# A change to a kernel

A Trainium2 kernel in raw Bass. Each change is traced through the code before it is run; then its result is given, and at the end why.

## The inputs

From the reference program:

~~~python
kernel_name = 'mk_gnn_ffn_d1_gnn_r16_8a17b1'
~~~

The reference program's inputs, by name, type and shape:

~~~text
x: float32 [6250, 256]
src: int32 [100000]
dst: int32 [100000]
L0_gnn_W_in: float32 [256, 256]
L0_gnn_b_in: float32 [256]
L0_gnn_Wl: float32 [4, 256, 256]
L0_gnn_bl: float32 [4, 256]
L0_gnn_Wg: float32 [4, 256, 256]
L0_gnn_bg: float32 [4, 256]
L0_gnn_gamma: float32 [4, 256]
L0_gnn_beta: float32 [4, 256]
L0_ffn_Wr: float32 [256, 8]
L0_ffn_br: float32 [8]
L0_ffn_W1: float32 [8, 256, 512]
L0_ffn_b1: float32 [8, 512]
L0_ffn_W2: float32 [8, 512, 256]
L0_ffn_b2: float32 [8, 256]
L0_ffn_gamma: float32 [256]
L0_ffn_beta: float32 [256]
~~~

## The kernel

This version passes the check below. Parts that the changes do not touch are left out, as marked.

~~~python
import concourse.bass as bass
from concourse import mybir
from contextlib import ExitStack
F32 = mybir.dt.float32
F16 = mybir.dt.float16
BF16 = mybir.dt.bfloat16
F8 = mybir.dt.float8e4
I32 = mybir.dt.int32
I16 = mybir.dt.int16
U32 = mybir.dt.uint32
U16 = mybir.dt.uint16
U8 = mybir.dt.uint8
ALU = mybir.AluOpType
ACT = mybir.ActivationFunctionType
AX = mybir.AxisListType.X
ds = bass.ds
P = 128
N = 6250
NE = 100000
D = 256
KC = D // P
T = -(-N // P)
LAST = N - (T - 1) * P
NB = -(-NE // P)
CH = -(-NB // P)
WIN = 18
STEP_LO, STEP_HI = 13, 17
SLOTS = STEP_HI + WIN
PAIRS = T // 2
COLS = -(-NB // WIN) * WIN
PK = 5
LANES = 11
PARTS = -(-P // LANES)
WP = -(-T * LANES // 4) * 4
HALFP = WP // 2
FIELDS = -(-T // PK)
W = PK * P
HALF = W // 2
MG = 4
MLOOP = (T - 1) // (2 * MG)
XT = 2 * MG
PLANES = 3
RING = 3
LOOP = (T - 1) // RING
LAYERS = 4
SEVEN = 7
XS = 4
assert T % SEVEN == 0
EX, FF, TOP = 8, 512, 2
FC = FF // P
PADDST = (T + 1) * P - P // 2 + 8
EPS = 1e-5
SPAN = 30000.0
ROWNORM = 16.0
CAPACITY = float(-(-N * 5 // (4 * EX)))
DIV = -(-2048 // LANES)
CONSTS = 13
SUP = RING
GR = LOOP + 1
ZSCALE = 1024.0
TINY = 1e-15
SCAN = 512
TURN_AT, PRODUCT_AT = 0, 8
GROUP = 4
STARTS = tuple(range(0, 48, GROUP)) + (47, 48)
WIDTHS = (GROUP,) * 11 + (3, 1, 1)
GROUPS = len(STARTS)
PAIRED = (0, 1) * 6 + (2, 1)
COLUMN = (0,) * 12 + (3, 0)
LOOPED = 5
FIRST_ORDER = (1, 2, 3, 4, 5, 0, 6)
PIECES = 32
FULLEST = 2040.0
BOUND_M, MEAN_M, CONTEXT_M = 30, 31, 36
PRODUCTS_AT = {"first": {4: 48, 20: "mean", 24: "context"}, "four": {4: 0, 14: 1, 24: 2, 34: 3},
               "three": {5: 0, 17: 1, 29: 2, 41: 3}, 12: {8: 44, 34: 45}, 13: {10: 46, 36: 47}}
def hold(eng, sem, value):
    eng.wait_ge(sem, value)
    eng.nop(nofuse=True)
class Steps:
    def __init__(self, eng, sem):
        self.eng, self.sem, self.base, self.k = eng, sem, 0, 0
    def at(self, base):
        self.base, self.k = base, 0
    def done(self, ins):
        ins.then_inc(self.sem, 1)
        self.k += 1
    def wait(self):
        self.eng.wait_ge(self.sem, self.base + self.k)
    def hold(self):
        hold(self.eng, self.sem, self.base + self.k)
def build(nc, x, src, dst, W_in, b_in, Wl, bl, Wg, bg, gamma, beta, Wr, br, W1, b1, W2, b2, fgamma, fbeta, out):
    assert all(e * DIV >> 11 == e // LANES for e in range(P)) and 2 * PARTS <= 24 and 2 * PAIRS == T - 1
    assert RING * LOOP == T - 1 and 2 * MG * MLOOP == T - 1 and NB <= 2 * 512 and FIELDS <= 10
    A = nc.dram_tensor("adjacency", [T, P, T, P // 4], I32).ap()
    AG = nc.dram_tensor("adjacency_general", [FIELDS * PK, PLANES, P, T + 1, P], BF16).ap()
    ctx = ExitStack()
    with ctx:
        def sb(name, shape, dt=F32):
            return ctx.enter_context(nc.sbuf_tensor(name, shape, dt))
        def sem(name):
            return ctx.enter_context(nc.semaphore(name))
        tab = sb("tab", [P, 2 * T, 2 * D], F16)
        tabf = tab[:, :, :].rearrange("p t f -> p (t f)").bitcast(F32)
        X = tabf[:, 0:T * D].rearrange("p (t f) -> p t f", f=D)
        H = tabf[:, T * D:].rearrange("p (t f) -> p t f", f=D)
# ... lines 107 to 113 left out
        def part(region, words, size):
            at[0] += words
            assert at[0] <= size
            return region[:, at[0] - words:at[0]]
        def scratch(words, place=None):
            return part(spare if place is None else place, words, T * D)
# ... lines 120 to 127 left out
        before = scratch(T)
# ... lines 129 to 132 left out
        SUPW = SUP * P
# ... lines 134 to 154 left out
        RW = 11200
        region = sb("region", [P, RW])
        at[0] = 0
        def work(*shape):
            words = 1
            for k in shape:
                words *= k
            return part(region, words, RW)
# ... lines 163 to 169 left out
        LW = 2 * LAYERS * KC * D + 2 * D
# ... lines 171 to 241 left out
        flag = sb("flag", [1, 1], I32)
        degp = sb("degp", [P, T])
        root = sb("root", [P, T])
        dinv = sb("dinv", [P, T])
        gmax = sb("gmax", [P, 2 * LAYERS])
        bound = sb("bound", [P, LAYERS])
        upscale = sb("upscale", [P, LAYERS])
        c_back = sb("c_back", [P, LAYERS * T])
        c_layer = sb("c_layer", [P, LAYERS])
        wbound = sb("wbound", [P, LAYERS + 1])
        s_scale = sb("s_scale", [P, 1])
        s_back = sb("s_back", [P, 1])
        wscale = sb("wscale", [P, LAYERS])
        c_write = sb("c_write", [P, LAYERS * T])
        nmax = sb("nmax", [P, 2])
        nstd = sb("nstd", [P, 1])
        mv_all = sb("mv_all", [P, T, 2])
        rstd_all = sb("rstd_all", [P, T])
        st = sb("st", [P, 6])
        mv = sb("mv", [P, 2])
        mv2 = sb("mv2", [P, 2])
        drel = [sb(f"drel{b}", [P, WIN], F16) for b in range(2)]
        xst = sb("xst", [P, 6])
        xmv = sb("xmv", [P, 2])
        xsd = sb("xsd", [P, 1])
        xrs = sb("xrs", [P, 1])
        xnb_bias = sb("xnb_bias", [P, 1])
        sd = sb("sd", [P, 1])
        rs = sb("rs", [P, 1])
        sd2 = sb("sd2", [P, 1])
        Wr_s = sb("Wr_s", [P, KC, EX])
        br_s = sb("br_s", [1, EX])
        mcol = sb("mcol", [P, KC])
        ra = sb("ra", [1, 12, EX])
        rscal = sb("rscal", [1, 3, 4])
        topi = sb("topi", [1, EX], U32)
        topw = sb("topw", [P, TOP])
        b1_s = sb("b1_s", [P, TOP, FC])
        fgam = sb("fgam", [P, D])
        fbet = sb("fbet", [P, D])
        bank = [ctx.enter_context(nc.psum_tensor(f"bank{i}", [P, 512], F32)) for i in range(8)]
        T3 = [bank[i][:, 0:D].rearrange("p (k n) -> p k n", k=KC) for i in range(8)]
        sums = [[bank[0], bank[1]], [bank[2], bank[3]], [bank[6], bank[7]]]
        def diag_of(t):
            return diag_s[:, t, :] if t < T // 2 else diag_more[:, t - T // 2, :]
        raw_set = sem("raw_set")
        edges_in = sem("edges_in")
        wts_in = sem("wts_in")
        x0_in = sem("x0_in")
        x_in = [sem(f"x_in{c}") for c in range(MLOOP)]
        const_set = sem("const_set")
        pool_step = sem("pool_step")
        dve_setup = sem("dve_setup")
        raw_cast = sem("raw_cast")
        edges_T = sem("edges_T")
        before_set = sem("before_set")
        starts_sum = sem("starts_sum")
        hot_ready = sem("hot_ready")
        drel_ready = sem("drel_ready")
        hot_d_ready = sem("hot_d_ready")
        hot_used = sem("hot_used")
        words_ready = sem("words_ready")
        masks_ready = sem("masks_ready")
        staged = sem("staged")
        a_written = [sem(f"a_written{h}") for h in range(2)]
        deg_done = sem("deg_done")
        bad_set = sem("bad_set")
        bad_sum = sem("bad_sum")
        flag_set = sem("flag_set")
        g_hot = sem("g_hot")
        g_used = sem("g_used")
        g_words = sem("g_words")
        g_masked = sem("g_masked")
        g_staged = sem("g_staged")
        g_written = sem("g_written")
        g_deg = sem("g_deg")
        norms_done = sem("norms_done")
        sqrt_asked = sem("sqrt_asked")
        sqrt_done = sem("sqrt_done")
        wsq_set = sem("wsq_set")
        scales_set = sem("scales_set")
        dve_x = sem("dve_x")
        xvar_ready = sem("xvar_ready")
        xstd_ready = sem("xstd_ready")
        xscale_ready = sem("xscale_ready")
        xn_ready = sem("xn_ready")
        xnT_done = sem("xnT_done")
        xnT_copied = sem("xnT_copied")
        in_mm = sem("in_mm")
        h0_ready = sem("h0_ready")
        h0_summed = sem("h0_summed")
        hi0_ready = sem("hi0_ready")
        tab_ready = sem("tab_ready")
        hsum_ready = sem("hsum_ready")
        dve_start = sem("dve_start")
        mean_done = sem("mean_done")
        mean_copied = sem("mean_copied")
        ctx_done = sem("ctx_done")
        a_in = [sem(f"a_in{c}") for c in range(T // SEVEN)]
        a_used = [sem(f"a_used{c}") for c in range(T // SEVEN - 1)]
        own_in = sem("own_in")
        diag_ready = sem("diag_ready")
        s_high = sem("s_high")
        s_low = sem("s_low")
        dve_big = sem("dve_big")
        big_set = sem("big_set")
        big_out = sem("big_out")
        plane_in = sem("plane_in")
        plane_used = sem("plane_used")
        agg_done = sem("agg_done")
        wl_in = sem("wl_in")
        wmax_set = sem("wmax_set")
        wsum_done = sem("wsum_done")
        wscale_set = sem("wscale_set")
        whi_done = sem("whi_done")
        wx_ready = sem("wx_ready")
        mm_done = sem("mm_done")
        dve_tile = sem("dve_tile")
        var_ready = sem("var_ready")
        std_ready = sem("std_ready")
        h_ready = sem("h_ready")
        hi_ready = sem("hi_ready")
        x2_in = [sem(f"x2_in{u}") for u in range(XS)]
        x1_ready = sem("x1_ready")
        dve_end = sem("dve_end")
        var2_ready = sem("var2_ready")
        std2_ready = sem("std2_ready")
        xsum = sem("xsum")
        xmean_done = sem("xmean_done")
        xmean_copied = sem("xmean_copied")
        logits_done = sem("logits_done")
        dve_route = sem("dve_route")
        exp_asked = sem("exp_asked")
        exp_done = sem("exp_done")
        top_ready = sem("top_ready")
        w_ready = sem("w_ready")
        w_spread = sem("w_spread")
        scan_in = [sem(f"scan_in{b}") for b in range(2)]
        scan_done = sem("scan_done")
        lim_set = sem("lim_set")
        lim_sum = sem("lim_sum")
        b1_in = sem("b1_in")
        off_set = sem("off_set")
        sel_ready = sem("sel_ready")
        g_scale_set = sem("g_scale_set")
        w1_in = [sem(f"w1_in{a}") for a in range(TOP)]
        b2_in = sem("b2_in")
        w2_in = sem("w2_in")
        w1_high = sem("w1_high")
        w1_split = sem("w1_split")
        w2_high = sem("w2_high")
        w2_split = sem("w2_split")
        ew_ready = sem("ew_ready")
        xf_ready = sem("xf_ready")
        xfT_done = sem("xfT_done")
        xfT_copied = sem("xfT_copied")
        xfT_split = sem("xfT_split")
        g_high = sem("g_high")
        g_split = sem("g_split")
        up_done = sem("up_done")
        gelu_done = sem("gelu_done")
        down_done = sem("down_done")
        y_taken = sem("y_taken")
        dve_ffn = sem("dve_ffn")
        fvar_ready = sem("fvar_ready")
        pool_ffn = sem("pool_ffn")
        frstd_ready = sem("frstd_ready")
        out_ready = sem("out_ready")
        out_out = [sem(f"out_out{u}") for u in range(RING)]
        block = ctx.enter_context(nc.Block())
        CX = 2
        CT = 6
        CE = 4
        CF = 8
        OUT_PER = [16 * (LOOP + 1), 16 * LOOP, 16 * LOOP]
        def spans(f):
            return f * PK, min(PK, T - f * PK)
        def looped_groups(eng, step, l, i0, i1):
            with eng.Fori(i0, i1) as i:
                for h in range(2):
                    step(l * GROUPS + (2 * i + h), l * T + (2 * GROUP * i + GROUP * h), 2 * i + h,
                         2 * GROUP * i + GROUP * h, h, GROUP, 0)
        def one_group(step, l, g):
            step(l * GROUPS + g, l * T + STARTS[g], g, STARTS[g], PAIRED[g], WIDTHS[g], COLUMN[g])
        def rows(t):
            return P if t < T - 1 else LAST
        def in_group(i):
            return min(SUP, T - i * SUP) if 0 <= i < GR else 0
        def tiles3(eng, step):
            with eng.Fori(0, LOOP) as i:
                for u in range(RING):
                    step(i * RING + u, i, u, P)
            step(T - 1, LOOP, 0, LAST)
        def columns_all(step):
            step(0, 0, 0)
            for i in range(MLOOP):
                for k in range(1, 2 * MG + 1):
                    step(i * (2 * MG) + k, k, i)
        def every_word(eng, step):
            with eng.Fori(0, T) as m:
                with eng.Fori(0, FIELDS) as g:
                    step(m * FIELDS + g, m, g)
        def read_flag(eng):
            eng.wait_ge(flag_set, 1)
            return eng.value_load(flag[0:1, 0:1], min_val=0, max_val=1)
        def layers(eng, one):
            one(0, 0, False)
            with eng.Fori(1, LAYERS - 1) as l:
                one(l, l * T, False)
            one(LAYERS - 1, (LAYERS - 1) * T, True)
# ... lines 452 to 482 left out
            def write(h, m0, slot, width):
                sp.wait_ge(staged, m0 + width + 1)
                sp.dma_start(A[:, :, ds(m0, width), :].rearrange("t p m s -> p t (m s)"),
                             stage32[h][:, :, slot:slot + width, :].rearrange("p t m s -> p t (m s)")).then_inc(a_written[h], 16)
# ... lines 487 to 495 left out
            def layer_weights():
                sp.dma_start(bg_s, bg.rearrange("(o l) f -> o l f", o=1).to_broadcast([P, LAYERS, D])).then_inc(wl_in, 16)
                sp.dma_start(Wl_s, Wl.rearrange("l (k p) f -> p l k f", p=P)).then_inc(wl_in, 16)
                sp.dma_start(b1_all[:], b1.rearrange("e (p c) -> p e c", c=FC)).then_inc(b1_in, 16)
                sp.dma_start(Wg_s, Wg.rearrange("l (k p) f -> p (l k) f", p=P)).then_inc(wl_in, 16)
            def own_blocks():
                for t in range(T):
                    sp.dma_start(own_a[:, t * P // 4:(t + 1) * P // 4].bitcast(I32),
                                 A[t:t + 1, :, t:t + 1, :].rearrange("o p m s -> (o p) (m s)")).then_inc(own_in, 16)
            def fast():
                def load(gi, g, t0, w, c):
                    sp.dma_start(A32_s[:, c, 0:w, :],
                                 A[ds(t0, w), :, c * SEVEN:(c + 1) * SEVEN, :].rearrange("d p m s -> p d (m s)")
                                 ).then_inc(a_in[c], 16)
                def load_group(gi, g, t0, w):
                    for c in range(T // SEVEN):
                        if c < T // SEVEN - 1:
                            sp.wait_ge(a_used[c], gi)
                        else:
                            sp.wait_ge(agg_done, gi)
                        load(gi, g, t0, w, c)
                def last_groups(l):
                    for g in range(2 * LOOPED + 1, GROUPS):
                        load_group(l * GROUPS + g, g, STARTS[g], WIDTHS[g])
# ... lines 520 to 532 left out
                def planes(n, m, g):
                    sp.wait_ge(g_staged, n + 2)
                    for k in range(PLANES):
                        sp.dma_start(AG[ds(g * PK, PK), k, :, ds(m, 1), :].rearrange("t p m s -> p t (m s)"),
                                     gstage[:, k, :].rearrange("p (t s) -> p t s", s=P)).then_inc(g_written, 16)
# ... lines 538 to 572 left out
            def store(t, i, u, r):
                sp.wait_ge(out_ready, t + SUP + 1)
                sp.dma_start(out[ds(t * P, r), :], xb[0:r, u, :]).then_inc(out_out[u], 16)
# ... lines 576 to 611 left out
            def again(t, u, r):
                hold(pool, x1_ready, t + 1)
                nc.gpsimd.dma_start(xb[0:r, u, :], x[ds(t * P, r), :]).then_inc(x2_in[u], 16)
# ... lines 615 to 618 left out
            def rsqrt(t):
                r = rows(t)
                hold(pool, fvar_ready, t + 1)
                nc.gpsimd.tensor_scalar(sd[0:r, :], mv[0:r, 1:2], EPS, 1.0, ALU.add, ALU.mult).then_inc(pool_ffn, 1)
                hold(pool, pool_ffn, t + 1)
                nc.gpsimd.tensor_tensor(rs[0:r, :], sd[0:r, :], half_c[0:r, :], ALU.pow).then_inc(frstd_ready, 1)
# ... lines 625 to 627 left out
        def _(dve):
# ... lines 629 to 639 left out
            dve.wait_ge(raw_cast, 1)
            own.done(v.reduce_max(block_max[:], rawf[:], AX))
            dve.wait_ge(const_set, CONSTS)
            for k in range(CH):
# ... lines 644 to 690 left out
            def freed(m, slot):
                q = m // 2 - 1
                return 2 * q * WIN + (slot + 1 if slot < STEP_LO else WIN + min(slot - STEP_LO, WIN - 1) + 1)
            def relative(m):
                start = dve.value_load(starts[0:1, m:m + 1], min_val=0, max_val=COLS - WIN)
                v.tensor_scalar(drel[m % 2][:], dstf[:, ds(start, WIN)], tile_base[:, m:m + 1], None,
                                ALU.subtract).then_inc(drel_ready, 1)
            def hot_rows(m):
                if m > 1:
                    dve.wait_ge(hot_used, (m - 1) * WIN)
                dve.wait_ge(drel_ready, m + 1)
                v.tensor_tensor(hot_d[m % 2], rep[:], drel[m % 2][:].unsqueeze(1).to_broadcast([P, P, WIN]),
                                ALU.is_equal).then_inc(hot_d_ready, 1)
# ... lines 704 to 718 left out
                        hot_rows(0)
                    if at == 1:
                        dve.wait_ge(x_in[i] if k else x0_in, 32 if k and i == MLOOP - 1 else 16)
                        x_own.done(v.bn_stats(xst[:], X[:, m, :]))
                    if at == 2:
                        x_own.hold()
                        v.bn_aggr(xmv[:], xst[:]).then_inc(xvar_ready, 1)
                    if k and at == 6:
                        mask(m - 1, (k - 1) % 2)
                    if m < T - 1 and at == 9:
                        relative(m + 1)
                    if at == 10:
                        dve.wait_ge(xstd_ready, m + 1)
                        if k:
                            dve.wait_ge(xn_ready, m)
                        x_own.done(v.reciprocal(xrs[:], xsd[:]))
                    if at == 11:
                        x_own.wait()
                        v.tensor_scalar(xnb_bias[:], xmv[:, 0:1], xrs[:], -1.0, ALU.mult, ALU.mult).then_inc(xscale_ready, 1)
                    if m < T - 1 and at == 12:
                        hot_rows(m + 1)
                assert x_own.k == CX
            def mask(m, a):
                dve.wait_ge(words_ready, m + 2)
                dve.wait_ge(staged, m + 1)
                for s in range(4):
                    v.tensor_scalar(masked16[:, s, :], words16[:, a, :], 2 * s, 0x0303, ALU.logical_shift_right,
                                    ALU.bitwise_and).then_inc(masks_ready, 1)
            columns_all(hots)
            mask(T - 1, (T - 1) % 2)
            dve.wait_ge(masks_ready, 4 * T)
            dve.wait_ge(wts_in, WTS)
            v.tensor_tensor(Wsq, Win_s[:], Win_s[:], ALU.mult).then_inc(wsq_set, 1)
            own.done(v.tensor_reduce(gmax[:], layer_rows[:, LAYERS:3 * LAYERS, :], AX, ALU.max, apply_absolute_value=True))
            own.done(v.tensor_reduce(nmax[:, 1:2], bin_s[:], AX, ALU.max, apply_absolute_value=True))
            own.wait()
            own.done(v.scalar_tensor_tensor(out=bound[:, 1:LAYERS], in0=gmax[:, 0:LAYERS - 1], scalar=ROWNORM,
                                            in1=gmax[:, LAYERS:2 * LAYERS - 1], op0=ALU.mult, op1=ALU.add))
            dve.wait_ge(norms_done, 1)
            v.reduce_max(nmax[:, 0:1], bank[2][:, 0:D], AX).then_inc(sqrt_asked, 1)
            dve.wait_ge(deg_done, MG + 1 + T + 1)
            own.done(v.tensor_scalar(degp[:], bank[6][:, 0:T], FULLEST, None, ALU.min))
            own.wait()
            own.done(v.reduce_sum(bad[:], degp[:], AX))
            own.wait()
            dve.sem_inc(bad_set, 1)
            dve.wait_ge(bad_sum, 1)
            v.tensor_scalar(flag[:], bank[4][0:1, 0:1], float(NE), None, ALU.not_equal).then_inc(flag_set, 1)
            def general():
                def word(n, m, g):
                    with dve.Fori(0, COLS // WIN) as i:
                        for j in range(WIN):
                            q = (n * (COLS // WIN) + i) * WIN + j
                            c = ds(i * WIN + j, 1)
                            dve.wait_ge(g_used, q + 1)
                            v.tensor_scalar(ghot_d[:, :, j], iota[:], tile_base[:, ds(m, 1)], dstf[:, c], ALU.add,
                                            ALU.is_equal)
                            v.tensor_scalar(ghot_s[:, j, :], iota_w[:], group_base[:, ds(g, 1)], srcf[:, c], ALU.add,
                                            ALU.is_equal).then_inc(g_hot, 1)
                    dve.wait_ge(g_words, n + 2)
                    dve.wait_ge(g_staged, n + 1)
                    for k in range(PLANES):
                        ins = v.tensor_scalar(gmasked[:, k, :], gwords, 0xFF << (8 * k), None, ALU.bitwise_and)
                    ins.then_inc(g_masked, 1)
                every_word(dve, word)
                dve.wait_ge(g_deg, T * FIELDS + 2)
                own_big = Steps(dve, dve_big)
                own_big.done(v.tensor_scalar(big_int, bank[6][:, 0:T], 1.0, None, ALU.add))
                for k in range(PLANES):
                    own_big.wait()
                    own_big.done(v.tensor_scalar(big_part[:, k, :], big_int, 0xFF << (8 * k), None, ALU.bitwise_and))
                    own_big.wait()
                    own_big.done(v.tensor_copy(big_f[:, k, :], big_part[:, k, :]))
                own_big.wait()
                with dve.Fori(0, T) as t:
                    dve.wait_ge(big_out, (t + 1) * (16 * PLANES))
                    for k in range(PLANES):
                        ins = v.tensor_scalar(big_diag[:, k, :], ident[:], big_f[:, k, ds(t, 1)], None, ALU.mult)
                    ins.then_inc(big_set, 1)
                dve.wait_ge(big_out, 16 * PLANES * (T + 1))
            f = read_flag(dve)
            with dve.If(f == 1):
                general()
            v.tensor_scalar(degp[:], bank[6][:, 0:T], 1.0, None, ALU.add).then_inc(sqrt_asked, 1)
            dve.wait_ge(sqrt_done, 1)
            own.done(v.scalar_tensor_tensor(out=bound[:, 0:1], in0=nstd[:], scalar=ROWNORM, in1=nmax[:, 1:2],
                                            op0=ALU.mult, op1=ALU.add))
            own.wait()
            own.done(v.tensor_scalar(bound[:], bound[:], 1e-30, 1.0 / SPAN, ALU.max, ALU.mult))
            own.wait()
            own.done(v.reciprocal(upscale[:], bound[:]))
            own.wait()
            dve.wait_ge(sqrt_done, 2)
            own.done(v.reciprocal(dinv[:], root[:]))
            own.wait()
            own.done(v.tensor_scalar(c_write[:, 0:T], dinv[:], upscale[:, 0:1], None, ALU.mult))
            own.wait()
            dve.sem_inc(scales_set, 1)
            for l in range(1, LAYERS):
                own.done(v.tensor_scalar(c_write[:, l * T:(l + 1) * T], dinv[:], upscale[:, l:l + 1], None, ALU.mult))
            own.done(v.reduce_max(wbound[:, LAYERS:LAYERS + 1], degp[:], AX))
            own.wait()
            def low(n, to, h, at, made):
                dve.wait_ge(made, n + 1)
                v.scalar_tensor_tensor(out=tab[:, to, D:2 * D], in0=h, scalar=c_write[:, ds(at, 1)],
                                       in1=tab[:, to, 0:D], op0=ALU.mult, op1=ALU.subtract).then_inc(tab_ready, 1)
            def add_rows(t, h):
                return v.scalar_tensor_tensor(out=hsum[:], in0=h, scalar=valid[:, ds(t, 1)], in1=hsum[:],
                                              op0=ALU.mult, op1=ALU.add)
            def first_low(t):
                low(t, T + t, X[:, t, :], t, hi0_ready)
            with dve.Fori(0, T // SEVEN) as i:
                for k in range(SEVEN):
                    first_low(i * SEVEN + k)
            dve.wait_ge(h0_summed, 1)
            own.done(v.tensor_copy(hsum[:], bank[5][:, D:2 * D]))
            own.wait()
            dve.wait_ge(tab_ready, T)
            dve.sem_inc(hsum_ready, 1)
            dve.wait_ge(wl_in, 48)
            v.tensor_reduce(wbound[:, 0:LAYERS], Wl_s.rearrange("p l k f -> p l (k f)"), AX, ALU.max,
                            apply_absolute_value=True).then_inc(wmax_set, 1)
            def diagonal(t):
                v.scalar_tensor_tensor(out=diag_of(t), in0=ident[:], scalar=degp[:, t:t + 1], in1=own_a8[:, t, :], op0=ALU.mult,
                                       op1=ALU.add).then_inc(diag_ready, 1)
            dve.wait_ge(own_in, 16 * T)
            for t in range(T // 2):
                diagonal(t)
            dve.wait_ge(wsum_done, 1)
            own.done(v.tensor_scalar(s_back[:], bank[6][:, LAYERS:LAYERS + 1], 2.0, None, ALU.mult))
            own.done(v.tensor_scalar(wbound[:, 0:LAYERS], bank[6][:, 0:LAYERS], 1e-30, 1.0 / SPAN, ALU.max, ALU.mult))
            own.wait()
            v.reciprocal(wscale[:], wbound[:, 0:LAYERS]).then_inc(wscale_set, 1)
            own.done(v.reciprocal(s_scale[:], s_back[:]))
            own.done(v.scalar_tensor_tensor(out=c_layer[:], in0=wbound[:, 0:LAYERS], scalar=s_back[:], in1=bound[:], op0=ALU.mult,
                                            op1=ALU.mult))
            own.wait()
            for l in range(LAYERS):
                own.done(v.tensor_scalar(c_back[:, l * T:(l + 1) * T], dinv[:], c_layer[:, l:l + 1], None, ALU.mult))
            for l in range(LAYERS):
                dve.wait_ge(whi_done, l + 1)
                own.done(v.scalar_tensor_tensor(out=Wx[:, 1, l, :, :], in0=Wl_s[:, l, :, :], scalar=wscale[:, l:l + 1],
                                                in1=Wx[:, 0, l, :, :], op0=ALU.mult, op1=ALU.subtract))
            own.wait()
            own.done(v.tensor_tensor(blg[:], blg[:], bg_s, ALU.add))
            own.wait()
            for t in range(T // 2, T):
                diagonal(t)
            dve.wait_ge(diag_ready, T)
            dve.sem_inc(wx_ready, 1)
            tile_own = Steps(dve, dve_tile)
            end_own = Steps(dve, dve_end)
            start_own = Steps(dve, dve_start)
            def moments(t):
                end_own.at(t * CE)
                hold(dve, x1_ready, t + XS + 1)
                end_own.done(v.bn_stats(st[:], H[:, t, :]))
                end_own.hold()
                end_own.done(v.bn_aggr(mv2[:], st[:]))
                end_own.wait()
                v.tensor_copy(mv_all[:, t, :], mv2[:]).then_inc(var2_ready, 1)
            def normal(t):
                end_own.at(t * CE + 2)
                dve.wait_ge(std2_ready, t + 1)
                end_own.done(v.reciprocal(rstd_all[:, ds(t, 1)], sd2[:]))
                end_own.wait()
                end_own.done(v.tensor_scalar(Zg, H[:, t, :], mv_all[:, t, 0:1], rstd_all[:, ds(t, 1)],
                                             ALU.subtract, ALU.mult))
                end_own.wait()
                add_rows(t, Zg).then_inc(xsum, 1)
            def one(l, n0, last):
                here, there = ((l + 1) & 1) * T, (l & 1) * T
                first = isinstance(l, int) and l == 0
                def start():
                    start_own.at(l * 2)
                    dve.wait_ge(ctx_done, l + 1)
                    start_own.done(v.tensor_tensor(bias[:], bank[5][:, D:2 * D], blg[:, l, :], ALU.add))
                    start_own.done(v.memset(hsum[:], 0.0))
                    start_own.hold()
                def split(gi, pair, w, col):
                    for k in range(KC):
                        dve.wait_ge(s_high, gi * KC + (k + 1))
                        v.scalar_tensor_tensor(out=sT[:, 1, k, col * P:(col + w) * P], in0=sums[pair][k][:, 0:w * P],
                                               scalar=s_scale[:], in1=sT[:, 0, k, col * P:(col + w) * P], op0=ALU.mult,
                                               op1=ALU.subtract).then_inc(s_low, 1)
                def norm(n, t, g, d, between=None):
                    late = last and not (isinstance(t, int) and t == 0)
                    if late:
                        moments(t - 1)
                        normal(t - 1)
                    tile_own.at(n * CT)
                    dve.wait_ge(mm_done, n + 1)
                    tile_own.done(v.scalar_tensor_tensor(out=Z, in0=bank[4][:, 0:D], scalar=c_back[:, ds(n, 1)],
                                                         in1=bias[:], op0=ALU.mult, op1=ALU.add))
                    tile_own.wait()
                    tile_own.done(v.tensor_scalar(Zn, Z, 0.0, None, ALU.max))
                    tile_own.hold()
                    tile_own.done(v.bn_stats(st[:], Zn))
                    tile_own.hold()
                    v.bn_aggr(mv[:], st[:]).then_inc(var_ready, 1)
                    if between:
                        between()
                    dve.wait_ge(std_ready, n + 1)
                    tile_own.done(v.reciprocal(rs[:], sd[:]))
                    tile_own.wait()
                    tile_own.done(v.tensor_scalar(Z, Zn, mv[:, 0:1], rs[:], ALU.subtract, ALU.mult))
                    tile_own.wait()
                    tile_own.done(v.tensor_tensor(Zg, Z, gam[:, l, :], ALU.mult))
                    tile_own.wait()
                    assert tile_own.k == CT
                    v.tensor_tensor(hf, Zg, bet[:, l, :], ALU.add).then_inc(h_ready, 1)
                    dve.wait_ge(h_ready, n + 1)
                    if not last:
                        add_rows(t, hf)
                        low(n, there + t, hf, n + T, hi_ready)
                        return
                    dve.wait_ge(x2_in[d], 16 * (g + 1))
                    v.tensor_tensor(H[:, t, :], hf, xb[:, d, :], ALU.add).then_inc(x1_ready, 1)
                def group(gi, n0, g, t0, pair, w, col, scan=False):
                    split(gi, pair, w, col)
                    if isinstance(g, int) and g == 0:
                        start()
                    for d in range(w):
                        piece = None
                        if scan:
                            def piece(b=d % 2):
                                q = 2 * g + d // 2
                                dve.wait_ge(scan_in[b], q * 16 + 16)
                                v.tensor_reduce(w_lim[:, ds(q + b * 2 * EX, 1)], scan_s[b], AX, ALU.max,
                                                apply_absolute_value=True).then_inc(scan_done, 1)
                        norm(n0 + d, t0 + d, g, d, piece)
                def scanned(*to):
                    group(*to, scan=first)
                one_group(scanned, l, 0)
# ... lines 953 to 962 left out
                def last_split():
                    split(l * GROUPS + 13, PAIRED[13], WIDTHS[13], COLUMN[13])
# ... lines 965 to 972 left out
                if first:
# ... lines 974 to 976 left out
                    dve.wait_ge(b1_in, 16)
                    v.tensor_reduce(e_lim[:, 2 * EX:], b1_all[:], AX, ALU.max, apply_absolute_value=True).then_inc(lim_set, 1)
            layers(dve, one)
            dve.wait_ge(xsum, T)
# ... lines 981 to 1001 left out
            def softmax(a, b, width, k):
                own.done(v.reduce_max(rscal[:, k, 0:1], a, AX))
                own.wait()
                v.tensor_scalar(rscal[:, k, 1:2], rscal[:, k, 0:1], -1.0, None, ALU.mult).then_inc(exp_asked, 1)
                dve.wait_ge(exp_done, k + 1)
                own.done(v.reciprocal(rscal[:, k, 3:4], rscal[:, k, 2:3]))
                own.wait()
                own.done(v.tensor_scalar(b, ra[:, 8, 0:width], rscal[:, k, 3:4], None, ALU.mult))
                own.wait()
# ... lines 1011 to 1023 left out
            def choose(a):
                e = dve.value_load(topi[0:1, a:a + 1], min_val=0, max_val=EX - 1)
                v.tensor_copy(e_sel[:, a, :].unsqueeze(2), e_tab[:, :, ds(e, 1)]).then_inc(sel_ready, 1)
            def xf_low(t):
                i, u, r = t // SUP, t % SUP, rows(t)
                dve.wait_ge(xfT_copied, t + 1)
                v.scalar_tensor_tensor(out=xfT[:, i % 2, 1, :, u * P:u * P + r], in0=T3[3 + u % 2][:, :, 0:r],
                                       scalar=ZSCALE, in1=xfT[:, i % 2, 0, :, u * P:u * P + r], op0=ALU.mult,
                                       op1=ALU.subtract).then_inc(xfT_split, 1)
            k = TOP
            own.done(v.reduce_max(rscal[:, k, 0:1], t8[:, 0:TOP], AX))
            own.wait()
            v.tensor_scalar(rscal[:, k, 1:2], rscal[:, k, 0:1], -1.0, None, ALU.mult).then_inc(exp_asked, 1)
# ... lines 1037 to 1048 left out
            def w1_low(a):
                for k in range(a * KC, (a + 1) * KC):
                    dve.wait_ge(w1_high, k + 1)
                    v.scalar_tensor_tensor(out=W1x[:, 1, k, :], in0=W1_s[:, k, :], scalar=e_sel[:, a, 0:1],
                                           in1=W1x[:, 0, k, :], op0=ALU.mult, op1=ALU.subtract).then_inc(w1_split, 1)
            def w2_low(a):
                dve.wait_ge(w2_high, a + 1)
                v.scalar_tensor_tensor(out=W2x[:, 1, a, :, :], in0=W2_s[:, a, :, :], scalar=e_sel[:, a, 1:2],
                                       in1=W2x[:, 0, a, :, :], op0=ALU.mult, op1=ALU.subtract).then_inc(w2_split, 1)
            def g_low(i, f):
                q, w = i * TOP * FC + f, in_group(i) * P if in_group(i) == SUP else LAST
                dve.wait_ge(g_high, q + 1)
                v.scalar_tensor_tensor(out=gx[:, i % 2, 1, f, 0:w], in0=gT[:, q % RING, 0:w],
                                       scalar=g_scale[:, f // FC:f // FC + 1], in1=gx[:, i % 2, 0, f, 0:w], op0=ALU.mult,
                                       op1=ALU.subtract).then_inc(g_split, 1)
            def gathered(t):
                u, r = t % SUP, rows(t)
                dve.wait_ge(down_done, t + 1)
                v.scalar_tensor_tensor(out=Zg[0:r], in0=bank[5 + u][0:r, 0:D], scalar=y_scale[0:r, :],
                                       in1=xf_s[0:r, t % (4 * SUP), :], op0=ALU.mult, op1=ALU.add).then_inc(y_taken, 1)
                hold(dve, y_taken, t + 1)
                own.done(v.bn_stats(st[0:r, :], Zg[0:r]))
                own.hold()
                v.bn_aggr(mv[0:r, :], st[0:r, :]).then_inc(fvar_ready, 1)
# ... lines 1073 to 1089 left out
            own.wait()
            own.done(v.reduce_max(e_most[:, 0:1], e_reach[:], AX))
            own.wait()
            own.done(v.tensor_scalar(e_most[:, 1:2], e_most[:, 0:1], 1.0 / SPAN, None, ALU.mult))
# ... lines 1094 to 1128 left out
                def mine(f):
                    if i < GR:
                        g_low(i, f)
                def before(u, step):
                    if u < in_group(i - 1):
                        step((i - 1) * SUP + u)
                def turned(u):
                    if u < in_group(i + 1):
                        xf_low((i + 1) * SUP + u)
# ... lines 1138 to 1142 left out
                turned(0)
                mine(2)
                if late:
                    result((i - 1) * SUP - 1)
                before(0, gathered)
                mine(3)
                before(0, result)
                mine(4)
                turned(1)
                mine(5)
                turned(2)
                before(1, gathered)
                mine(6)
                before(1, result)
                mine(7)
                if i == 0:
                    b2_rows()
                    for a in range(TOP):
                        w2_low(a)
            for i in range(GR + 1):
                ffn(i)
        @block.scalar
        def _(act):
            a = nc.scalar
            act.sem_inc(scan_done, 2)
            for s in (staged, words_ready, g_words, g_staged):
                act.sem_inc(s, 1)
            def unpack(m, k, i, between=None):
                h, slot = k // MG % 2, k % MG
                if slot == 0:
                    act.wait_ge(a_written[h], 16 * (i + k // (2 * MG) + 1))
                    act.wait_ge(deg_done, m + 1)
                for f in sorted(range(PARTS), key=lambda f: f % 4):
                    n = min(LANES, P - f * LANES)
                    if f < 4:
                        hold(act, masks_ready, m * 4 + f + 1)
                    counts = masked8[:, f % 4, 0:T * LANES, f // 4].rearrange("p (t s) -> p t s", s=LANES)
                    ins = a.activation(stage[h][:, :, slot, f * LANES:f * LANES + n], counts[:, :, 0:n], ACT.Copy,
                                       saturate=False)
                    if between and f == 4:
                        between()
                ins.then_inc(staged, 1)
            def h0(t):
                hold(act, in_mm, t + 1)
                a.activation(X[:, t, :], bank[7][:, 0:D], ACT.Copy).then_inc(h0_ready, 1)
            def extract(m, k, i):
                act.wait_ge(xvar_ready, m + 1)
                a.activation(xsd[:], xmv[:, 1:2], ACT.Sqrt, bias=eps_c[:]).then_inc(xstd_ready, 1)
                if k:
                    act.wait_ge(xnT_done, m)
                    a.activation(xnT[:], T3[4], ACT.Copy).then_inc(xnT_copied, 1)
                    unpack(m - 1, k - 1, i)
                hold(act, xscale_ready, m + 1)
                a.activation(xnb[:], X[:, m, :], ACT.Identity, scale=xrs[:], bias=xnb_bias[:]).then_inc(xn_ready, 1)
                if k:
                    h0(m - 1)
                act.wait_ge(hot_used, (m + 1) * WIN)
                for half in range(2):
                    ins = a.activation(words[:, k % 2, half * HALFP:(half + 1) * HALFP],
                                       bank[k % 2 * 2 + half][:, 0:HALFP], ACT.Copy)
                ins.then_inc(words_ready, 1)
            columns_all(extract)
            def last_rows():
                act.wait_ge(xnT_done, T)
                a.activation(xnT[:], T3[4], ACT.Copy).then_inc(xnT_copied, 1)
            unpack(T - 1, 2 * MG, MLOOP - 1, last_rows)
            h0(T - 1)
            act.wait_ge(sqrt_asked, 1)
            a.activation(nstd[:], nmax[:, 0:1], ACT.Sqrt).then_inc(sqrt_done, 1)
            def general():
                act.wait_ge(a_written[0], 16 * (MLOOP + 2))
                act.wait_ge(a_written[1], 16 * (MLOOP + 2))
                def word(n, m, g):
                    act.wait_ge(g_used, (n + 1) * COLS + WIN)
                    act.wait_ge(g_masked, n + 1)
                    for half in range(2):
                        ins = a.activation(gwords[:, half * HALF:(half + 1) * HALF], bank[half][:, 0:HALF], ACT.Copy)
                    ins.then_inc(g_words, 1)
                    act.wait_ge(g_masked, n + 2)
                    act.wait_ge(g_written, (n + 1) * (16 * PLANES))
                    act.wait_ge(g_deg, n + 1)
                    ins = a.activation(gstage, gmasked, ACT.Copy)
                    ins.then_inc(g_staged, 1)
                every_word(act, word)
                act.wait_ge(g_written, 16 * PLANES * (T * FIELDS + 1))
            f = read_flag(act)
            with act.If(f == 1):
                general()
            act.wait_ge(sqrt_asked, 2)
            a.activation(root[:], degp[:], ACT.Sqrt).then_inc(sqrt_done, 1)
            def high(n, to, h, at, asked, done):
                act.wait_ge(asked, n + 1)
                a.activation(tab[:, to, 0:D], h, ACT.Copy, scale=c_write[:, ds(at, 1)]).then_inc(done, 1)
            act.wait_ge(a_written[0], 16 * (MLOOP + 2))
            act.wait_ge(a_written[1], 16 * (MLOOP + 2))
            act.wait_ge(scales_set, 1)
            with act.Fori(0, T // SEVEN) as i:
                for k in range(SEVEN):
                    t = i * SEVEN + k
                    a.activation(tab[:, T + t, 0:D], X[:, t, :], ACT.Copy, scale=c_write[:, ds(t, 1)]).then_inc(hi0_ready, 1)
            act.wait_ge(wscale_set, 1)
            for l in range(LAYERS):
                a.activation(Wx[:, 0, l, :, :], Wl_s[:, l, :, :], ACT.Copy, scale=wscale[:, l:l + 1]).then_inc(whi_done, 1)
            def mean_copy(l):
                act.wait_ge(mean_done, l + 1)
                a.activation(mean_s, T3[5], ACT.Copy).then_inc(mean_copied, 1)
            act.wait_ge(wx_ready, 1)
            def spread(t):
                act.wait_ge(var2_ready, t + 1)
                a.activation(sd2[:], mv_all[:, t, 1:2], ACT.Sqrt, bias=eps_c[:]).then_inc(std2_ready, 1)
            def one(l, n0, last):
                there = (l & 1) * T
                first = isinstance(l, int) and l == 0
                mean_copy(l)
                def high_sums(gi, free, pair, w, col):
                    act.wait_ge(agg_done, gi + 1)
                    if not (isinstance(free, int) and free == 0):
                        act.wait_ge(mm_done, free)
                    for k in range(KC):
                        a.activation(sT[:, 0, k, col * P:(col + w) * P], sums[pair][k][:, 0:w * P], ACT.Copy,
                                     scale=s_scale[:]).then_inc(s_high, 1)
                def norm(n, t, between=None):
                    if last and not (isinstance(t, int) and t == 0):
                        spread(t - 1)
                    act.wait_ge(var_ready, n + 2)
                    a.activation(sd[:], mv[:, 1:2], ACT.Sqrt, bias=eps_c[:]).then_inc(std_ready, 1)
                    if between:
                        between()
                    if not last:
                        high(n, there + t, hf, n + T, h_ready, hi_ready)
                def fetch(q):
                    act.wait_ge(scan_done, q * 2 + 2)
                    for b, w in enumerate((W1, W2)):
                        a.dma_start(scan_s[b], w.rearrange("e a b -> (e a b)").rearrange("(c p f) -> c p f", p=P, f=SCAN)[
                            ds(q, 1), :, :].rearrange("o p f -> (o p) f")).then_inc(scan_in[b], 16)
                def group(gi, n0, g, t0, pair, w, col, scan=False):
                    if scan:
                        fetch(2 * g)
                    high_sums(gi, n0, pair, w, col)
                    for d in range(w):
                        norm(n0 + d, t0 + d)
                        if scan and d == 1:
                            fetch(2 * g + 1)
                def scanned(*to):
                    group(*to, scan=first)
                one_group(scanned, l, 0)
                one_group(scanned, l, 1)
                looped_groups(act, scanned, l, 1, PIECES // (2 * GROUP))
                for g in range(PIECES // GROUP, 2 * LOOPED + 1):
                    one_group(group, l, g)
                n0, t0 = l * T + STARTS[11], STARTS[11]
                high_sums(l * GROUPS + 11, n0, PAIRED[11], WIDTHS[11], COLUMN[11])
                norm(n0, t0)
                norm(n0 + 1, t0 + 1)
                high_sums(l * GROUPS + 12, n0, PAIRED[12], WIDTHS[12], COLUMN[12])
                norm(n0 + 2, t0 + 2)
                def last_sums():
                    high_sums(l * GROUPS + 13, n0 + 1, PAIRED[13], WIDTHS[13], COLUMN[13])
                norm(n0 + 3, t0 + 3, last_sums)
                norm(n0 + 4, t0 + 4)
                if last:
                    spread(T - 1)
            layers(act, one)
            act.wait_ge(xmean_done, 1)
            a.activation(mcol[:], bank[5][:, 0:KC], ACT.Copy).then_inc(xmean_copied, 1)
            def xf(t):
                r = rows(t)
                if t >= 4 * SUP:
                    act.wait_ge(y_taken, t - 4 * SUP + 1)
                a.activation(xf_s[0:r, t % (4 * SUP), :], H[0:r, t, :], ACT.Identity, scale=rstd_all[0:r, t:t + 1],
                             bias=off_all[0:r, t:t + 1]).then_inc(xf_ready, 1)
            def xf_high(t):
                i, u, r = t // SUP, t % SUP, rows(t)
                act.wait_ge(xfT_done, t + 1)
                a.activation(xfT[:, i % 2, 0, :, u * P:u * P + r], T3[3 + u % 2][:, :, 0:r], ACT.Copy,
                             scale=ZSCALE).then_inc(xfT_copied, 1)
            def exponent(k, row, width):
                act.wait_ge(exp_asked, k + 1)
                a.activation(ra[:, 8, 0:width], ra[:, row, 0:width], ACT.Exp, bias=rscal[:, k, 1:2],
                             accum_out=rscal[:, k, 2:3]).then_inc(exp_done, 1)
            exponent(0, 0, EX)
            act.wait_ge(off_set, 1)
            for u in range(SUP):
                xf(u)
            exponent(1, 6, EX)
            for u in range(SUP - 1):
                xf_high(u)
            exponent(2, 7, TOP)
            a.activation(idle_gelu[:], rscal[:, 0, 0:1], ACT.Gelu)
            def w1_high_part(e):
                act.wait_ge(sel_ready, e + 1)
                act.wait_ge(w1_in[e], 32)
                for k in range(e * KC, (e + 1) * KC):
                    a.activation(W1x[:, 0, k, :], W1_s[:, k, :], ACT.Copy, scale=e_sel[:, e, 0:1]).then_inc(w1_high, 1)
            def w2_high_part(e):
                act.wait_ge(w2_in, 16 * TOP)
                a.activation(W2x[:, 0, e, :, :], W2_s[:, e, :, :], ACT.Copy, scale=e_sel[:, e, 1:2]).then_inc(w2_high, 1)
            def gelu(i, f):
                q, e, w = i * TOP * FC + f, f // FC, in_group(i) * P if in_group(i) == SUP else LAST
                act.wait_ge(up_done, q + 1)
                if q >= RING:
# ... lines 1344 to 1352 left out
            AHEAD = (3, 6, 7)
# ... lines 1354 to 1372 left out
        def _(pe):
# ... lines 1374 to 1388 left out
            def clear(start):
                return mm(bank[6][:, 0:FIELDS * PK], zero_b[:], zero_b[:, 0:FIELDS * PK], start=start, stop=not start)
            def degrees(m, k):
                h, slot = k // MG % 2, k % MG
                hold(pe, staged, m + 2)
                for t in range(T):
                    ins = mm(bank[6][:, t:t + 1], stage[h][:, t, slot, :], one_b[:], start=False, stop=False)
                ins.then_inc(deg_done, 1)
# ... lines 1397 to 1418 left out
            def turn(t):
                pe.wait_ge(xn_ready, t + 1)
                for k in range(KC):
                    ins = nc.tensor.transpose(T3[4][:, k, :], xnb[:, k * P:(k + 1) * P], ident[:])
                ins.then_inc(xnT_done, 1)
            def product(t):
                pe.wait_ge(xnT_copied, t + 1)
                if isinstance(t, int) and t == 0:
                    pe.wait_ge(wts_in, WTS)
                mm(bank[7][:, 0:D], ones[0:1, :], bin_s[0:1, :], start=True, stop=False)
                for k in range(KC):
                    ins = mm(bank[7][:, 0:D], xnT[:, k, :], Win_s[:, k, :], start=False, stop=k == KC - 1)
                ins.then_inc(in_mm, 1)
            def add_mean(t, weights):
                pe.wait_ge(h0_ready, t + 1)
                return mm(bank[5][:, D:2 * D], weights[:], X[:, t, :], start=False,
                          stop=isinstance(t, int) and t == T - 1)
# ... lines 1436 to 1453 left out
                    def blocks(i, start, stop):
                        for j in range(WIN):
                            q = (n * (COLS // WIN) + i) * WIN + j
                            pe.wait_ge(g_hot, q + 1)
                            for half in range(2):
                                ins = mm(bank[half][:, 0:HALF], ghot_d[:, :, j], ghot_s[:, j, half * HALF:(half + 1) * HALF],
                                         start=start and j == 0, stop=stop and j == WIN - 1)
                            ins.then_inc(g_used, 1)
# ... lines 1462 to 1477 left out
            def product_u(n, l, col):
                if isinstance(n, int) and n == 0:
                    pe.wait_ge(wx_ready, 1)
                pe.wait_ge(var_ready, n + 1)
                parts = [(a, b, k) for a, b in ((0, 0), (0, 1), (1, 0)) for k in range(KC)]
                for q, (a, b, k) in enumerate(parts):
                    ins = mm(bank[4][:, 0:D], sT[:, a, k, col * P:(col + 1) * P], Wx[:, b, l, k, :], start=q == 0,
                             stop=q == len(parts) - 1)
                ins.then_inc(mm_done, 1)
            def mean(l):
                pe.wait_ge(hsum_ready, l + 1)
                for k in range(KC):
                    ins = mm(T3[5][:, k, :], hsum[:, k * P:(k + 1) * P], mean_w[:] if l else ident[:], start=True,
                             stop=True)
                ins.then_inc(mean_done, 1)
            def weight_bound():
                pe.wait_ge(wmax_set, 1)
                mm(bank[6][:, 0:LAYERS + 1], ones[:], wbound[:], start=True, stop=True).then_inc(wsum_done, 1)
            def context(l):
                pe.wait_ge(mean_copied, l + 1)
                for k in range(KC):
                    ins = mm(bank[5][:, D:2 * D], mean_s[:, k, :], Wg_s[:, l * KC + k, :], start=k == 0, stop=k == KC - 1)
                ins.then_inc(ctx_done, 1)
            def fast():
                def product_of(l, g, t):
                    pe.wait_ge(s_low, 4 + (l * GROUPS + g + 1) * KC)
                    product_u(l * T + t, l, COLUMN[g] + t - STARTS[g])
# ... lines 1505 to 1611 left out
            def turn(t):
                u, r = t % SUP, rows(t)
                pe.wait_ge(xf_ready, t + 1)
                if t > 1:
                    pe.wait_ge(xfT_split, t - 2 if u == 1 else t - 1 if u == 2 else t)
                for k in range(KC):
                    ins = nc.tensor.transpose(T3[3 + u % 2][:, k, 0:r], xf_s[0:r, t % (4 * SUP), k * P:(k + 1) * P],
                                              ident[0:r, 0:r])
                ins.then_inc(xfT_done, 1)
# ... lines 1621 to 1624 left out
            SPLIT = ((0, 0), (0, 1), (1, 0))
# ... lines 1626 to 1666 left out
WTS = 16 * (2 + 3 + 4)
_INS = ["x", "src", "dst", "L0_gnn_W_in", "L0_gnn_b_in", "L0_gnn_Wl", "L0_gnn_bl", "L0_gnn_Wg", "L0_gnn_bg",
        "L0_gnn_gamma", "L0_gnn_beta", "L0_ffn_Wr", "L0_ffn_br", "L0_ffn_W1", "L0_ffn_b1", "L0_ffn_W2", "L0_ffn_b2",
        "L0_ffn_gamma", "L0_ffn_beta"]
def kernel(**inputs):
# ... lines 1672 to 1676 left out
    for name in _INS:
        a = np.ascontiguousarray(inputs[name])
        arrays[f"in_{name}"] = a
        args.append(nc.dram_tensor(f"in_{name}", a.shape, mybir.dt.from_np(a.dtype), kind="ExternalInput").ap())
    out = nc.dram_tensor("out", [N, D], F32, kind="ExternalOutput").ap()
# ... lines 1682 to 1685 left out
~~~

## The check

Each version is built for the chip and then run in the instruction-level simulator with its race detector on. The run must end, and the outputs must be finite and agree with the reference within bounds. A version can fail by a data race, a semaphore race, a deadlock, NaN or inf, wrong values, a read of memory that it has not written, or a refusal by the build. The simulator fills memory that was never written with NaN and refuses most reads of bytes that still belong to an earlier tile.

## Change 1, to the kernel above

~~~diff
--- before.py
+++ after.py
@@ -343,6 +343,7 @@
         diag_ready = sem("diag_ready")
         s_high = sem("s_high")
         s_low = sem("s_low")
+        s_rooted = sem("s_rooted")
         dve_big = sem("dve_big")
         big_set = sem("big_set")
         big_out = sem("big_out")
@@ -816,7 +817,11 @@
             dve.sem_inc(scales_set, 1)
             for l in range(1, LAYERS):
                 own.done(v.tensor_scalar(c_write[:, l * T:(l + 1) * T], dinv[:], upscale[:, l:l + 1], None, ALU.mult))
-            own.done(v.reduce_max(wbound[:, LAYERS:LAYERS + 1], degp[:], AX))
+            own.done(v.reduce_max(s_back[:], degp[:], AX))
+            own.wait()
+            own.done(v.tensor_tensor(s_scale[:], s_back[:], s_back[:], ALU.mult))
+            own.wait()
+            own.done(v.tensor_tensor(wbound[:, LAYERS:LAYERS + 1], s_scale[:], s_scale[:], ALU.mult))
             own.wait()
             def low(n, to, h, at, made):
                 dve.wait_ge(made, n + 1)
@@ -845,10 +850,12 @@
             for t in range(T // 2):
                 diagonal(t)
             dve.wait_ge(wsum_done, 1)
-            own.done(v.tensor_scalar(s_back[:], bank[6][:, LAYERS:LAYERS + 1], 2.0, None, ALU.mult))
             own.done(v.tensor_scalar(wbound[:, 0:LAYERS], bank[6][:, 0:LAYERS], 1e-30, 1.0 / SPAN, ALU.max, ALU.mult))
             own.wait()
             v.reciprocal(wscale[:], wbound[:, 0:LAYERS]).then_inc(wscale_set, 1)
+            dve.wait_ge(s_rooted, 2)
+            own.done(v.tensor_scalar(s_back[:], s_back[:], 2.02, None, ALU.mult))
+            own.wait()
             own.done(v.reciprocal(s_scale[:], s_back[:]))
             own.done(v.scalar_tensor_tensor(out=c_layer[:], in0=wbound[:, 0:LAYERS], scalar=s_back[:], in1=bound[:], op0=ALU.mult,
                                             op1=ALU.mult))
@@ -1240,6 +1247,10 @@
                 for k in range(SEVEN):
                     t = i * SEVEN + k
                     a.activation(tab[:, T + t, 0:D], X[:, t, :], ACT.Copy, scale=c_write[:, ds(t, 1)]).then_inc(hi0_ready, 1)
+            act.wait_ge(wsum_done, 1)
+            a.activation(s_back[:], bank[6][:, LAYERS:LAYERS + 1], ACT.Sqrt).then_inc(s_rooted, 1)
+            act.wait_ge(s_rooted, 1)
+            a.activation(s_back[:], s_back[:], ACT.Sqrt).then_inc(s_rooted, 1)
             act.wait_ge(wscale_set, 1)
             for l in range(LAYERS):
                 a.activation(Wx[:, 0, l, :, :], Wl_s[:, l, :, :], ACT.Copy, scale=wscale[:, l:l + 1]).then_inc(whi_done, 1)
~~~

### Trace

1. The diff, hunk by hunk.
 - Hunk 1 adds one semaphore, `s_rooted`.
 - Hunk 2 (DVE) replaces the row maximum written straight into `wbound[:, LAYERS]` with three steps: maximum into `s_back`, its square into `s_scale`, and the square of that into `wbound[:, 4:5]`.
 - Hunk 3 (DVE) drops the read of `bank[6][:, 4:5]` times 2.0. It waits for `s_rooted` 2, multiplies `s_back` by 2.02 in place, then goes on to the reciprocal.
 - Hunk 4 (ACT) waits for `wsum_done`, writes `s_back = Sqrt(bank[6][:, 4:5])`, waits for `s_rooted` 1, and takes Sqrt again in place.

2. Hunk 1, semaphore space. N = 6250 gives T = 49, so MLOOP = 6, `a_in` has 7 and `a_used` has 6. The printed list comes to roughly 150 names with the arrays. The core has 256, of which some are reserved, so one more likely fits.

3. Hunk 1, who counts on `s_rooted`. Only the two ACT activations increment it, by 1 each. The first wait, `act.wait_ge(s_rooted, 1)`, stands between them, so the second increment cannot meet it. The DVE wait asks for 2, which needs both. Nothing clears it. No wait can be met by the wrong increment.

4. Hunk 2, same-engine order on DVE. The vector page warns that a read after a write on this engine needs a semaphore. `own.done(v.reduce_max(s_back...))` is followed by `own.wait()`, then the first square, `own.wait()`, the second square, `own.wait()`. Each link of the chain is waited for. `own` gains two increments here and loses none overall in hunk 3 (one line removed, one added). `Steps.wait` uses `base + k` from the Python count, so later values shift with it. No printed line of another engine waits on `dve_setup` by a constant.

5. Hunk 2, early use of `s_back` and `s_scale`. Do earlier readers exist? The printed readers of `s_scale` are `high_sums` and `split`, in the layers. ACT enters the layers after `act.wait_ge(wx_ready, 1)`, and DVE enters after its own setup. The temporary contents are therefore seen only by the setup lines. Each byte is written before its first read: `s_back` by the maximum, `s_scale` by the square.

6. Hunk 2 to PE. `weight_bound` waits for `wmax_set` 1, then reads `wbound[:, 0:5]` with `ones`. The increment is on the DVE `tensor_reduce` into columns 0 to 3, and DVE had already waited on `own` after writing column 4, so all five columns are complete. The matmul writes `bank[6][:, 0:5]` with `start=True, stop=True`, in fp32, as before.

7. Hunk 4, does ACT's write of `s_back` race DVE's read of it in the first square? The square completed before the `own.wait()` that precedes `wmax_set`. The chain `wmax_set` → PE → `wsum_done` → ACT orders them. ACT's second activation reads what its first wrote, after `s_rooted` 1. DVE then touches `s_back` only after `s_rooted` 2. Every handover has a wait.

8. Hunk 4, deadlock. ACT previously stopped at `wscale_set`, which DVE raises only after its own `wsum_done` wait. ACT's new wait for `wsum_done` is thus implied by a wait already there. DVE needs `hi0_ready` for `tab_ready`, and those 49 activations stand before the new lines. DVE raises `wscale_set` before waiting for `s_rooted`, and ACT needs only `wsum_done` to raise that to 2. The dependencies run PE → ACT → DVE, with no edge back.

9. Hunks 3 and 4, PSUM bank 6. DVE still reads `bank[6][:, 0:LAYERS]` after `wsum_done`, and ACT now reads `bank[6][:, 4:5]` after the same semaphore. Nothing orders the two reads. The Trainium skill's page "PSUM — Partial Sum Buffer" says two engines on one bank and quadrant at once collide on the chip even when both read and the columns differ. So this is a true hazard on silicon if they meet in time.

10. Do they meet? After the `tensor_reduce` that raises `wmax_set`, DVE issues `for t in range(T // 2): diagonal(t)`, which is 24 operations over 128 columns, and waits for `own_in`. At roughly 151 + 128 cycles each that is some 290 ns apiece, about 7 µs. Meanwhile PE does one five-column matmul once it reaches `weight_bound`, and ACT, already past its table fills, reads one column. Even with a table load of about 2.7 µs, ACT's read ends before DVE arrives. If PE reaches `weight_bound` late, the two could start together; the lines of PE's order around it are left out. Between two reads no byte changes, so no value depends on the order. A memory race needs a write, and neither access is one; only a detector that counts unordered reads of one bank would object.

11. Bank 6 as the target of later writes. `sums[2]` is banks 6 and 7, used by group 12. Is ACT's new read finished by then? It completes before `s_rooted` 2, hence before DVE's `wx_ready`. PE's `product_u` at n = 0 waits for `wx_ready`; the aggregation order of `fast` is partly left out, but DVE's old read relied on that same gate. ACT also cannot raise `s_high` for group 0 before passing these lines, and products need `s_low`, which follows `s_high`.

12. Hunk 3, DVE order. `s_back * 2.02`, `own.wait()`, then the reciprocal and `c_layer`. Both read a finished `s_back`. The earlier `own.wait()` covers `wbound[:, 0:4]` for `c_layer`. The later `own.wait()` covers `c_layer` before `c_back`. `s_scale` is overwritten after its only temporary reader was waited for.

13. Operand legality. Sqrt from fp32 PSUM into a `[P, 1]` fp32 SBUF tile is allowed for ScalarE, and `root` uses the same call without a bias. `tensor_tensor` with both inputs `s_back` starts in one quadrant. The immediate 2.02 is fp32.

14. Values. The old bound was twice the sum of the 128 row maxima. The new one is 2.02 times the fourth root of the sum of fourth powers. That is at least 2.02 times the largest `degp`. The aggregated row weighs its neighbours with their counts and its diagonal with `degp` (`diagonal`), so its weight is at most 2·`degp`. `tab` is bounded by SPAN = 30000 since `dinv` ≤ 1. So scaled sums stay near or below 30000·2/2.02 ≈ 29700, under fp16's 65504.

15. Rounding and range. The ScalarE page measures Sqrt off by up to 58 ULP, far below the 1 % slack. For degrees around 40 the sum is about 128 · 2.56e6 = 3.3e8; even a degree of 1e5 gives about 1e22, inside fp32. `degp` is at least 1, so nothing divides by zero. `c_layer` multiplies by the same `s_back` whose reciprocal scaled the sums, so the factor cancels. The scaled sums grow by tens, which leaves the fp16 low part less near the subnormals.

16. Weighing. Synchronization, legality and arithmetic close. The riskiest new access is ACT's read of `bank[6][:, 4:5]`: `wsum_done` closes it against PE's write, and `s_rooted` then `wx_ready` against reuse. What remains is the unordered read pair on bank 6, likely separated by the 24 diagonals and harmless to values. A pass is forecast, with a bank conflict as the alternative.

Verdict before the run: it passes the check (chance of passing: 81 in 100).

### Result

The version failed with a data race.

~~~text
PsumBankConflict: PSUM bank conflict (core 0): Activation READ(bank6) and the earlier DVE READ(bank6) both use PSUM bank 6, partitions 0-31, and nothing orders them: the earlier instruction is DVE instruction #1478 and engine Activation is only synchronized with DVE instructions through #1453.
Prior Instruction I-15504 : DVE TensorScalarPtr wait:S[wsum_done]>=1 out=[dt.float32@wbound_set:[[5, 128], [1, 4]]] in=[dt.float32@bank6_set:[[512, 128], [1, 4]], 0.000000000000000000000000000001, 0.000033333333333333335] op0=AluOpType.max reverse0=False op1=AluOpType.mult reverse1=False apply_transpose=False is_tensor_scalar_addr=False is_scalar_tensor_tensor=False is_tensor_tensor_scan=False negate_second_output=False  update:S[dve_setup]++1
Current Instruction I-23797 : ACT Activation wait:S[wsum_done]>=1 out=[dt.float32@s_back_set:[[1, 128], [1, 1]]] in=[dt.float32@bank6_set+4:[[512, 128], [1, 1]], 0, 1, 0] func=ActivationFunctionType.Sqrt  update:S[s_rooted]++1
~~~

## Trying a fix

Step 9 found this fault. The message's ACT Sqrt into `s_back` and DVE `TensorScalarPtr` on columns 0 to 3 both wait only for `wsum_done`, in bank 6. A repair can order them; `wscale_set` already follows DVE's completed read through `own.wait()`, so ACT can wait there.

~~~diff
--- before.py
+++ after.py
@@ -1249,4 +1249,5 @@
                     a.activation(tab[:, T + t, 0:D], X[:, t, :], ACT.Copy, scale=c_write[:, ds(t, 1)]).then_inc(hi0_ready, 1)
             act.wait_ge(wsum_done, 1)
+            act.wait_ge(wscale_set, 1)
             a.activation(s_back[:], bank[6][:, LAYERS:LAYERS + 1], ACT.Sqrt).then_inc(s_rooted, 1)
             act.wait_ge(s_rooted, 1)
~~~

DVE raises `wscale_set` on a reciprocal issued after `own.wait()` has covered its bank 6 read, so ACT's Sqrt comes after that read. No cycle appears: DVE raises it before waiting for `s_rooted` 2, and ACT then supplies both increments. Later bank 6 writes likely stay behind `wx_ready` and the layer sums, though part of PE's order is left out. The remaining risk is a hidden fault in the new scale's values, which looks small. Chance of passing: 90 in 100.

The patched version passed the check.

The pass confirms that the unordered read pair is gone and that no fault hid behind it in the simulator; the patched version was not run on a chip. The patch cures the fault. It gives up the overlap of ACT's two roots with DVE's bound and reciprocal, and orders slightly more than the read needs. The waits on `wsum_done` before it and on `wscale_set` after it are now redundant but harmless.

## Why change 1 failed

The Trainium skill's PSUM page decides the case: two engines on one bank and quadrant at once collide, read against read and disjoint columns included. Before the change DVE alone read the result of `weight_bound`, so its one queue kept those reads apart. On a chip such an overlap raises `PSUM_COLLISION` and gives mostly wrong data; whether these two reads would overlap was not run.

The trace in hindsight. Step 9 found the exact pair and called it a true hazard on silicon. Step 10 then closed it with "A memory race needs a write" and an estimate of about 7 µs for the diagonals. Neither is an order: a duration guards nothing where no wait links the engines. In the simulated run the DVE read even came first, against the step's claim that "ACT's read ends before DVE arrives".

The step's phrase "no value depends on the order" also passes over the PSUM page, by which colliding readers mostly get wrong data. The step did name a detector that would object, yet the verdict gave a pass 81 in 100. Step 16 also wrote that synchronization closes and called the pair "harmless to values"; neither holds while the two reads are unordered. The two waits on `wsum_done`, with no semaphore from either read to the other, showed the fault before the run.

Step 15 leans on 58 ULP, which the ScalarE page measured only in [1,2). Its generation budget for sqrt is 65536 ULP, so the slack of 1 % was not established that way, though step 14's distance from 65504 leaves room. The patched version keeps that arithmetic and passed within the check's bounds.

To carry over. When a change moves one PSUM read to another engine, look for a semaphore, or a chain of them, that orders it against every access of another engine to that bank and quadrant, reads of other columns included. A shared starting wait or an estimated time gap is not such an order.
